# A change to a kernel

A Trainium2 kernel in Tile. Each change is traced through the code before it is run; then its result is given, and at the end why.

## The inputs

From the reference program:

~~~python
kernel_name = 'mk_gnn_resnorm_d1_gnn_128_8f17db'
def setup_inputs(seed: int = 0):
    np.random.seed(seed)
    _w = jnp.asarray
    def _rec_inputs():
        import jax
        import jax.numpy as jnp
        _gk = jax.random.key(seed)
        x = -0.0008691 + 1 * jax.random.normal(jax.random.fold_in(_gk, 1), (50000, 128), jnp.float32)
        _s = jax.random.randint(jax.random.fold_in(_gk, 2), (800000,), 0, 50000, jnp.int32)
        _d = jax.random.randint(jax.random.fold_in(_gk, 3), (800000,), 0, 50000, jnp.int32)
        _loop = jnp.arange(50000, dtype=jnp.int32)
        src = jnp.concatenate([_s, _d, _loop])
        dst = jnp.concatenate([_d, _s, _loop])
        _o = jnp.argsort(dst, stable=True)
        src = src[_o]
        dst = dst[_o]
        edge_type_2 = jax.random.randint(jax.random.fold_in(_gk, 12), (1650000,), 0, 2, jnp.int32)
        return x, src, dst, edge_type_2
    x, src, dst, edge_type_2 = _rec_inputs()
    def _L0_gnn_setup():
        import jax, jax.numpy as jnp
        import numpy as np
        IN_DIM = 128
        OUT_DIM = 128
        N_NODES = 10000
        N_EDGES = 640000
        key = jax.random.key(seed)
        ks = jax.random.split(key, 9)
        X = jax.random.normal(ks[0], (N_NODES, IN_DIM), dtype=jnp.float32)
        edge_index = jax.random.randint(ks[1], (2, N_EDGES), 0, N_NODES, dtype=jnp.int64)
        edge_types = jax.random.randint(ks[2], (N_EDGES,), 0, 2, dtype=jnp.int64)
        s = 1.0 / np.sqrt(IN_DIM)
        W_data = jax.random.uniform(ks[3], (OUT_DIM, IN_DIM), minval=-s, maxval=s, dtype=jnp.float32)
        b_data = jax.random.uniform(ks[4], (OUT_DIM,), minval=-s, maxval=s, dtype=jnp.float32)
        W_control = jax.random.uniform(ks[5], (OUT_DIM, IN_DIM), minval=-s, maxval=s, dtype=jnp.float32)
        b_control = jax.random.uniform(ks[6], (OUT_DIM,), minval=-s, maxval=s, dtype=jnp.float32)
        W_self = jax.random.uniform(ks[7], (OUT_DIM, IN_DIM), minval=-s, maxval=s, dtype=jnp.float32)
        b_self = jax.random.uniform(ks[8], (OUT_DIM,), minval=-s, maxval=s, dtype=jnp.float32)
        return {'X': X, 'edge_index': edge_index, 'edge_types': edge_types, 'W_data': W_data, 'b_data': b_data, 'W_control': W_control, 'b_control': b_control, 'W_self': W_self, 'b_self': b_self}
    _L0_gnn_all = _L0_gnn_setup()
    _L0_gnn_in = {k: v for k, v in _L0_gnn_all.items() if k in ('W_data', 'b_data', 'W_control', 'b_control', 'W_self', 'b_self', )}
    del _L0_gnn_all
    return {
        "x": x,
        "src": src,
        "dst": dst,
        "edge_type_2": edge_type_2,
        "L0_gnn_W_data": _L0_gnn_in["W_data"],
        "L0_gnn_b_data": _L0_gnn_in["b_data"],
        "L0_gnn_W_control": _L0_gnn_in["W_control"],
        "L0_gnn_b_control": _L0_gnn_in["b_control"],
        "L0_gnn_W_self": _L0_gnn_in["W_self"],
        "L0_gnn_b_self": _L0_gnn_in["b_self"],
    }
~~~

## The kernel

This version passes the check below. Parts that the changes do not touch are left out, as marked.

~~~python
import numpy as np
from contextlib import ExitStack
import concourse.bacc as bacc
import concourse.bass as bass
import concourse.tile as tile
from concourse import mybir
from concourse._compat import with_exitstack
from concourse.bass_utils import run_bass_kernel_spmd
from concourse.masks import make_identity
F32 = mybir.dt.float32
BF16 = mybir.dt.bfloat16
I32 = mybir.dt.int32
AF = mybir.ActivationFunctionType
ALU = mybir.AluOpType
AX = mybir.AxisListType
SP = mybir.EngineType.SP
DVE = mybir.EngineType.DVE
ACT = mybir.EngineType.Activation
N = 50000
D = 128
E = 1650000
P = 128
EPS = 1e-5
CH = 128
DST_PAD = 65536
R = 7
W = 36
Q = 4
B = 128
# ... lines 30 to 36 stand in the diff
LAST = REST - (RCH - 1) * CH
assert RCH <= C
GB = 10
# ... lines 40 to 45 stand in the diff
EPAD = NCH * CH
BIG = 16384.0
NB = 125
BLOCKS = N // NB
G = 8
BGROUPS = BLOCKS // G
QB = -(-BLOCKS // P)
assert NB * BLOCKS == N and G * BGROUPS == BLOCKS and (QB * P) % G == 0 and NCH < BIG
# ... lines 54 to 79 stand in the diff
    nc.sync.dma_start(first_i.rearrange("p b q -> p (b q)"), row_bcast(dst_first))
    base = keep.tile([P, BL, 1], F32, name="base")
    nc.vector.tensor_scalar(base, first_i[:, :, 0:1], 0.0, float(N - B), op0=ALU.max, op1=ALU.min)
    nc.vector.memset(base[:, 0:1, :], 0.0)
    nc.vector.memset(base[:, NBLK - 1:, :], float(N - B))
    begin = keep.tile([P, BL, Q], F32, name="begin")
    nc.vector.tensor_tensor(begin, first_i, base.to_broadcast([P, BL, Q]), op=ALU.subtract)
    nc.vector.tensor_scalar(begin, begin, 0.0, float(B - W), op0=ALU.max, op1=ALU.min)
    place_i = keep.tile([1, BL, Q], I32, name="place_i")
    nc.vector.tensor_copy(place_i, begin[0:1, :, :])
    nc.vector.tensor_tensor(begin, begin, base.to_broadcast([P, BL, Q]), op=ALU.add)
    base_i = keep.tile([1, BL], I32, name="base_i")
    nc.vector.tensor_copy(base_i, base[0:1, :, 0])
    shift = keep.tile([1, NBLK], F32, name="shift")
    nc.vector.memset(shift, 0.0)
    nc.vector.tensor_tensor(shift[:, 1:], base[0:1, 1:NBLK, 0], base[0:1, :NBLK - 1, 0], op=ALU.subtract)
    shift_i = keep.tile([1, NBLK], I32, name="shift_i")
    nc.vector.tensor_scalar(shift_i, shift, 0.0, float(B), op0=ALU.max, op1=ALU.min)
# ... lines 98 to 105 stand in the diff
        nc.vector.memset(to_row[:, t, t:t + 1], 1.0)
    bias = keep.tile([3, D], F32, name="bias")
    for i, b in enumerate((c["b_data"], c["b_ctrl"], c["b_self"])):
        nc.scalar.dma_start(bias[i:i + 1, :], row_bcast(b, 1))
    RING = 3
    sums = [keep.tile([P, 3, 2 * B], F32, name=f"sums{i}") for i in range(RING)]
    for t in sums:
# ... lines 113 to 140 stand in the diff
                              skip_runtime_bounds_check_because="it was clamped to this")
    def window(b):
        at = base_of(b)
        xw = stp.tile([B, D], F32, name="xw", bufs=5)
        nc.sync.dma_start(xw, x[bass.ds(at, B), :])
        xT = stp.tile([P, B], F32, name="xT", bufs=5)
        nc.sync.dma_start(xT, x_t[:, bass.ds(at, B)])
# ... lines 148 to 158 stand in the diff
        cnt = ohp.tile([P, Q, 2 * W], BF16, name="cnt")
        with nc.allow_low_precision(reason="whole numbers up to R + 1"):
            whole = [q for q in range(Q) if len(chunks_of(b, q)) == R]
            n = len(whole)
            nc.vector.tensor_reduce(cnt[:, :n, :], ohs[b][:, :n * R, :].rearrange("p (q r) w -> p q w r", r=R),
                                    AX.X, ALU.add)
            for q in steps_of(b):
                if q not in whole:
                    k = chunks_of(b, q)
                    nc.vector.tensor_reduce(cnt[:, q, :], ohs[b][:, k[0]:k[-1] + 1, :].rearrange("p r w -> p w r"),
                                            AX.X, ALU.add)
        cnts[b] = cnt
    SHARE = X // 2
    TURN = SHARE // Q
    RANGE = dict(min_val=0, max_val=N - 1, skip_runtime_bounds_check_because="a node's number")
    def single_rows(b, q):
        if q == 0:
            ys[b] = stp.tile([X, D], F32, name="yx", bufs=AHEAD + 2)
        g, i = divmod(b, GB)
        both = []
# ... lines 179 to 185 stand in the diff
                dma.dma_start(ys[b][row:row + 1, :], x[bass.ds(node, 1), :])
    def products(b, q):
        g, i = divmod(b, GB)
        acc = ps.tile([P, 3, W], F32, name="acc")
        ks = chunks_of(b, q)
        for k in ks:
            if k == C:
                r, y = X, ys.pop(b)
            else:
                r = LAST if b == NBLK - 1 and k == RCH - 1 else P
# ... lines 196 to 202 stand in the diff
            nc.tensor.matmul(acc[:, 2, :], to_row[:, t, :], cnts[b][:, q, t * W:(t + 1) * W],
                             start=t == 0, stop=t == 1)
        accs[b, q] = acc
    def add(b, q):
        at = nc.values_load(place_i[0:1, b, q:q + 1], engines=[DVE], min_val=0, max_val=B - W,
                            skip_runtime_bounds_check_because="it was clamped to this")
        part = sums[b % RING][:, :, bass.ds(at, W)]
        nc.vector.tensor_tensor(part, accs.pop((b, q)), part, op=ALU.add)
    def take_over(b):
        at = nc.values_load(shift_i[0:1, b:b + 1], engines=[ACT], min_val=0, max_val=B,
                            skip_runtime_bounds_check_because="it was clamped to this")
        nc.scalar.copy(sums[b % RING][:, :, :B], sums[(b - 1) % RING][:, :, bass.ds(at, B)])
    def layer(b):
        a = sums[b % RING]
        po = ps_o.tile([B, D], F32, name="po")
        nc.tensor.matmul(po, xTs.pop(b), c["wselfT"], start=True, stop=False)
        nc.tensor.matmul(po, a[0:3, 2, :B], bias, start=False, stop=False)
        for t in range(2):
            nc.tensor.matmul(po, a[:, t, :B], c["wmsgT"][:, t * D:(t + 1) * D], start=False, stop=t == 1)
        pos[b] = po
    def moments(b):
        h = stp.tile([B, D], F32, name="h")
        nc.vector.scalar_tensor_tensor(h, pos.pop(b), 0.0, xws.pop(b), op0=ALU.max, op1=ALU.add)
        st = stp.tile([B, 6], F32, name="st")
        nc.vector.bn_stats(st, h)
        mv = stp.tile([B, 2], F32, name="mv")
        nc.vector.bn_aggr(mv, st)
        sd = stp.tile([B, 1], F32, name="sd")
        nc.scalar.activation(sd, mv[:, 1:2], AF.Sqrt, bias=c["eps"][:B, :])
        hs[b], mvs[b], sds[b] = h, mv, sd
    def store(b):
        mv = mvs.pop(b)
        rstd = stp.tile([B, 1], F32, name="rstd")
        nc.vector.reciprocal(rstd, sds.pop(b))
        o = stp.tile([B, D], F32, name="o")
# ... lines 238 to 243 stand in the diff
        for b in range(3):
            window(b)
# ... lines 246 to 267 stand in the diff
                    moments(b - 1)
                if q == 0 and b + AHEAD < NBLK:
# ... lines 270 to 285 stand in the diff
    nc.vector.tensor_reduce(gap[:, 0:1], shift, AX.X, ALU.min)
    nc.vector.tensor_reduce(gap[:, 1:2], shift, AX.X, ALU.max)
# ... lines 288 to 298 stand in the diff
    nc.vector.tensor_copy(c["bad"], total)
def general(ctx, tc, c, x, src, dst, etype, out):
    nc = tc.nc
    ident, eps, wmsgT, wselfT = c["ident"], c["eps"], c["wmsgT"], c["wselfT"]
    const = ctx.enter_context(tc.tile_pool(name="gen", bufs=1))
    dram = ctx.enter_context(tc.tile_pool(name="dram", bufs=1, space=bass.MemoryType.DRAM))
    table = dram.tile([N, 2 * D], F32, name="table")
    cext = dram.tile([2, NCH], F32, name="cext")
    bounds = dram.tile([2, QB * P], I32, name="bounds")
    node = const.tile([P, NB], F32, name="node")
    nc.gpsimd.iota(node, pattern=[[1, NB]], base=0, channel_multiplier=0,
                   allow_small_or_imprecise_dtypes=True)
    base = const.tile([P, BLOCKS], F32, name="base")
    nc.gpsimd.iota(base, pattern=[[NB, BLOCKS]], base=0, channel_multiplier=0,
                   allow_small_or_imprecise_dtypes=True)
    bmsg = const.tile([P, 2, D], F32, name="bmsg")
    bself = const.tile([P, D], F32, name="bself")
    nc.sync.dma_start(bmsg[:, 0, :], row_bcast(c["b_data"]))
    nc.sync.dma_start(bmsg[:, 1, :], row_bcast(c["b_ctrl"]))
    nc.sync.dma_start(bself, row_bcast(c["b_self"]))
    first_t = const.tile([1, QB * P], I32, name="first_t")
    last_t = const.tile([1, QB * P], I32, name="last_t")
    most_t = const.tile([1, QB * P // G], I32, name="most_t")
    with tc.tile_pool(name="tab", bufs=2) as tab, \
            tc.tile_pool(name="rng", bufs=2) as rng, \
            tc.tile_pool(name="rng1", bufs=1) as rng1, \
            tc.tile_pool(name="tab_ps", bufs=2, space=bass.MemoryType.PSUM) as tab_ps:
        cmm = rng1.tile([P, 2, CPP], F32, name="cmm")
        dst_c = dst.rearrange("(p c e) -> p c e", p=P, e=CH)
        PART = 26
        for c0 in range(0, CPP, PART):
            c1 = min(c0 + PART, CPP)
            d_sb = rng.tile([P, PART, CH], I32, name="d_sb")
            nc.scalar.dma_start(d_sb[:, :c1 - c0, :], dst_c[:, c0:c1, :])
            nc.vector.tensor_reduce(cmm[:, 0, c0:c1], d_sb[:, :c1 - c0, :], AX.X, ALU.min)
            nc.vector.tensor_reduce(cmm[:, 1, c0:c1], d_sb[:, :c1 - c0, :], AX.X, ALU.max)
        nc.scalar.dma_start(cext.rearrange("m (p c) -> p m c", p=P), cmm)
        lo = rng1.tile([P, QB], F32, name="lo")
        hi = rng1.tile([P, QB], F32, name="hi")
        nc.gpsimd.iota(lo, pattern=[[P * NB, QB]], base=0, channel_multiplier=NB,
                       allow_small_or_imprecise_dtypes=True)
        nc.vector.tensor_scalar(hi, lo, float(NB), None, op0=ALU.add)
        PIECES = 8
        W = NCH // PIECES
        part_f = rng1.tile([P, QB, PIECES], F32, name="part_f")
        part_l = rng1.tile([P, QB, PIECES], F32, name="part_l")
        for i in range(PIECES):
            ext = rng.tile([P, 2, W], F32, name="ext")
            for m in range(2):
                nc.scalar.dma_start(ext[:, m, :], row_bcast(cext[m, i * W:(i + 1) * W]))
            num_f = rng.tile([P, W], F32, name="num_f")
            nc.gpsimd.iota(num_f, pattern=[[1, W]], base=i * W - int(BIG), channel_multiplier=0,
                           allow_small_or_imprecise_dtypes=True)
            num_l = rng.tile([P, W], F32, name="num_l")
            nc.gpsimd.iota(num_l, pattern=[[1, W]], base=i * W + 1, channel_multiplier=0,
                           allow_small_or_imprecise_dtypes=True)
            for q in range(QB):
                s_f = rng.tile([P, W], F32, name="s_f")
                nc.vector.scalar_tensor_tensor(s_f, ext[:, 1, :], lo[:, q:q + 1], num_f,
                                               op0=ALU.is_ge, op1=ALU.mult)
                nc.vector.tensor_reduce(part_f[:, q, i:i + 1], s_f, AX.X, ALU.min)
                s_l = rng.tile([P, W], F32, name="s_l")
                nc.vector.scalar_tensor_tensor(s_l, ext[:, 0, :], hi[:, q:q + 1], num_l,
                                               op0=ALU.is_lt, op1=ALU.mult)
                nc.vector.tensor_reduce(part_l[:, q, i:i + 1], s_l, AX.X, ALU.max)
        fl = rng1.tile([P, 2, QB], F32, name="fl")
        nc.vector.tensor_reduce(fl[:, 0, :], part_f, AX.X, ALU.min)
        nc.vector.tensor_reduce(fl[:, 1, :], part_l, AX.X, ALU.max)
        fl_i = rng1.tile([P, 2, QB], I32, name="fl_i")
        nc.vector.tensor_scalar(fl_i[:, 0, :], fl[:, 0, :], BIG, None, op0=ALU.add)
        nc.vector.tensor_copy(fl_i[:, 1, :], fl[:, 1, :])
        with nc.allow_non_contiguous_dma(reason="a few numbers"):
            for m in range(2):
                nc.scalar.dma_start(bounds[m].rearrange("(q p) -> p q", p=P), fl_i[:, m, :])
        nc.scalar.dma_start(first_t, bounds[0:1, :])
        nc.scalar.dma_start(last_t, bounds[1:2, :])
        span = rng1.tile([1, QB * P], F32, name="span")
        nc.vector.tensor_tensor(span, last_t, first_t, op=ALU.subtract)
        nc.vector.tensor_reduce(most_t, span.rearrange("o (g j) -> o g j", j=G), AX.X, ALU.max)
        J = 10
        rows = P * J
        def messages(x_sb, y_sb, np_, js):
            for j0 in range(0, js, 2):
# ... lines 382 to 386 left out
                nc.scalar.copy(xT[:, :n, :np_], pt[:, :n, :np_])
                py = tab_ps.tile([P, 2, 2 * D], F32, name="py")
                for j in range(n):
                    nc.tensor.matmul(py[:np_, j, :], xT[:, j, :np_], wmsgT, start=True, stop=True)
                    nc.vector.tensor_tensor(y_sb[:np_, j0 + j, :], py[:np_, j, :],
                                            bmsg[:np_].rearrange("p t d -> p (t d)"), op=ALU.add)
        for r0 in range(0, N, rows):
            n = min(rows, N - r0)
            np_, js = (P, J) if n == rows else (n, 1)
# ... lines 396 to 404 left out
    grp = ctx.enter_context(tc.tile_pool(name="grp", bufs=2))
    idxp = ctx.enter_context(tc.tile_pool(name="idxp", bufs=G))
    ohp = ctx.enter_context(tc.tile_pool(name="ohp", bufs=2))
    gat = ctx.enter_context(tc.tile_pool(name="gat", bufs=2 * U))
    ps = ctx.enter_context(tc.tile_pool(name="ps", bufs=2, space=bass.MemoryType.PSUM))
    ps_t = ctx.enter_context(tc.tile_pool(name="ps_t", bufs=2, space=bass.MemoryType.PSUM))
    CHUNK_OK = "the search for it gives no other number"
    def unit(first, lo_col, acc_ps, started):
        def load(ap, name):
            t = idxp.tile([P, U], I32, name=name)
            nc.sync.dma_start(t, ap[bass.ds(first * CH, U * CH)].rearrange("(p k) -> p k", k=U))
            return t
        s, t, d = load(src, "s"), load(etype, "t"), load(dst, "d")
        ctl = idxp.tile([P, U], F32, name="ctl")
        nc.vector.tensor_scalar(ctl, t, 0.0, None, op0=ALU.not_equal)
        idx = idxp.tile([P, U], I32, name="idx")
        nc.vector.scalar_tensor_tensor(idx, s, 2.0, ctl, op0=ALU.mult, op1=ALU.add)
        rel = idxp.tile([P, U], F32, name="rel")
        nc.vector.tensor_scalar(rel, d, lo_col, None, op0=ALU.subtract)
        oh = ohp.tile([P, U, NB], F32, name="oh")
        nc.vector.tensor_tensor(oh, rel[:, :, None].to_broadcast([P, U, NB]),
                                node[:, None, :].to_broadcast([P, U, NB]), op=ALU.is_equal)
        for k in range(U):
            y = gat.tile([P, D], F32, name="y")
            nc.gpsimd.indirect_dma_start(
                out=y, out_offset=None, in_=table_rows,
                in_offset=bass.IndirectOffsetOnAxis(ap=idx[:, k:k + 1], axis=0))
            nc.tensor.matmul(acc_ps, oh[:, k, :], y, start=not started and k == 0, stop=k == U - 1)
    with tc.For_i(0, BGROUPS, 1) as g:
        x_g = grp.tile([NB, G, D], F32, name="x_g")
        nc.scalar.dma_start(x_g, x[bass.ds(g * (G * NB), G * NB), :].rearrange("(j p) d -> p j d", p=NB))
        lo_g = grp.tile([P, G], F32, name="lo_g")
        nc.vector.tensor_copy(lo_g, base[:, bass.ds(g * G, G)])
        acc = grp.tile([NB, G, D], F32, name="acc")
        for j in range(G):
            first = nc.values_load(first_t[0:1, bass.ds(g * G + j, 1)], engines=[SP], min_val=0,
                                   max_val=NCH - U, skip_runtime_bounds_check_because=CHUNK_OK)
            px = ps_t.tile([P, NB], F32, name="px")
            nc.tensor.transpose(px, x_g[:, j, :], ident[:NB, :NB])
            xT_b = grp.tile([P, NB], F32, name="xT_b")
            nc.scalar.copy(xT_b, px)
            pa = ps.tile([NB, D], F32, name="pa")
            nc.tensor.matmul(pa, xT_b, wselfT, start=True, stop=False)
            unit(first, lo_g[:, j:j + 1], pa, True)
            nc.vector.tensor_tensor(acc[:, j, :], pa, bself[:NB, :], op=ALU.add)
        most = nc.values_load(most_t[0:1, bass.ds(g, 1)], min_val=-NCH, max_val=NCH,
                              skip_runtime_bounds_check_because=CHUNK_OK)
        with tc.If(most > U):
            with tc.For_i(0, G, 1) as j:
                lo_j = grp.tile([P, 1], F32, name="lo_j")
                nc.vector.tensor_copy(lo_j, lo_g[:, bass.ds(j, 1)])
                b = g * G + j
                f = nc.values_load(first_t[0:1, bass.ds(b, 1)], min_val=0, max_val=NCH - U,
                                   skip_runtime_bounds_check_because=CHUNK_OK)
                e = nc.values_load(last_t[0:1, bass.ds(b, 1)], min_val=0, max_val=NCH - U,
                                   skip_runtime_bounds_check_because=CHUNK_OK)
                with tc.For_i(f + U, e, U) as c:
                    pr = ps.tile([NB, D], F32, name="pr")
                    c = nc.s_assert_within(c, 0, NCH - U, skip_runtime_bounds_check_because=CHUNK_OK)
                    unit(c, lo_j, pr, False)
                    nc.vector.tensor_tensor(acc[:, bass.ds(j, 1), :], acc[:, bass.ds(j, 1), :],
                                            pr[:, None, :], op=ALU.add)
        h = grp.tile([NB, G, D], F32, name="h")
        nc.vector.scalar_tensor_tensor(h, acc, 0.0, x_g, op0=ALU.max, op1=ALU.add)
        mv = grp.tile([NB, G, 2], F32, name="mv")
        for j in range(G):
            st = grp.tile([NB, 6], F32, name="st")
            nc.vector.bn_stats(st, h[:, j, :])
            nc.vector.bn_aggr(mv[:, j, :], st)
        sd = grp.tile([NB, G], F32, name="sd")
        nc.scalar.activation(sd, mv[:, :, 1], AF.Sqrt, bias=eps[:NB, :])
        rstd = grp.tile([NB, G], F32, name="rstd")
        nc.vector.reciprocal(rstd, sd)
        o = grp.tile([NB, G, D], F32, name="o")
        for j in range(G):
            nc.vector.tensor_scalar(o[:, j, :], h[:, j, :], mv[:, j, 0:1], rstd[:, j:j + 1],
                                    op0=ALU.subtract, op1=ALU.mult)
        nc.sync.dma_start(out[bass.ds(g * (G * NB), G * NB), :].rearrange("(j p) d -> p j d", p=NB), o)
@with_exitstack
def gnn_resnorm(
    ctx: ExitStack,
    tc: tile.TileContext,
    x: bass.AP,
    x_t: bass.AP,
# ... lines 489 to 494 stand in the diff
    dst: bass.AP,
    etype: bass.AP,
    w_data: bass.AP,
    b_data: bass.AP,
    w_ctrl: bass.AP,
    b_ctrl: bass.AP,
    w_self: bass.AP,
    b_self: bass.AP,
    out: bass.AP,
):
    nc = tc.nc
    const = ctx.enter_context(tc.tile_pool(name="const", bufs=1))
    ident = const.tile([P, P], F32, name="ident")
    make_identity(nc, ident)
    eps = const.tile([P, 1], F32, name="eps")
    nc.vector.memset(eps, EPS)
    wmsgT = const.tile([P, 2 * D], F32, name="wmsgT")
    wselfT = const.tile([P, D], F32, name="wselfT")
    with tc.tile_pool(name="wts", bufs=2) as wts, \
            tc.tile_pool(name="wts_ps", bufs=2, space=bass.MemoryType.PSUM) as wts_ps:
        for w, o in ((w_data, wmsgT[:, :D]), (w_ctrl, wmsgT[:, D:]), (w_self, wselfT)):
            w_sb = wts.tile([P, D], F32, name="w_sb")
            nc.scalar.dma_start(w_sb, w)
            pw = wts_ps.tile([P, D], F32, name="pw")
            nc.tensor.transpose(pw, w_sb, ident)
            nc.scalar.copy(o, pw)
    bad = const.tile([1, 1], I32, name="bad")
# ... lines 522 to 530 stand in the diff
_FLOATS = ["x", "L0_gnn_W_data", "L0_gnn_b_data", "L0_gnn_W_control", "L0_gnn_b_control",
           "L0_gnn_W_self", "L0_gnn_b_self"]
def kernel(**inputs):
    arrays = {k: np.ascontiguousarray(inputs[k], dtype=np.float32) for k in _FLOATS}
    for k, pad in (("src", 0), ("dst", DST_PAD), ("edge_type_2", 0)):
# ... lines 536 to 555 stand in the diff
    r = run_bass_kernel_spmd(nc, [{f"in_{k}": a for k, a in arrays.items()}], core_ids=[0])
    return r.results[0]["out_0"]
~~~

## The check

Each version is built for the chip and then run in the instruction-level simulator with its race detector on. The run must end, and the outputs must be finite and agree with the reference within bounds. A version can fail by a data race, a semaphore race, a deadlock, NaN or inf, wrong values, a read of memory that it has not written, or a refusal by the build. The simulator fills memory that was never written with NaN and refuses most reads of bytes that still belong to an earlier tile. Tile gives a tile its slot at its first write; tiles of one tag take their slots in the order in which the code first writes them, while other ready work may be reordered; a deadlock over slots is found when the kernel is built. The race detector takes semaphore waits and drains, with what follows from them, as order. Queue order serves between TensorE's matmuls and transposes, except in the row-tile case below; on another engine it does not order a compute instruction's write after an earlier compute instruction's read, whatever the distance. It also counts as data races, when nothing orders them, two engines on one PSUM bank and 32-partition quadrant, reads included; two matmuls from different row tiles of one tiling mode into one bank and quadrant; and two Pool instructions in which different Q7 cores both read or both write the same 16 partitions, the cores being counted from each operand's start partition. A wait on an engine's compute instruction covers its earlier compute instructions. Most reads of SBUF or PSUM bytes last written under another tensor's name are refused, padding included.

## Change 1, to the kernel above

~~~diff
--- before.py
+++ after.py
@@ -30,7 +30,8 @@
 C = R * Q
 X = 96
 C1 = C + 1
-BE = C * CH + X
+F = 22
+BE = C * CH + Q * F + X
 NBLK = -(-E // BE)
 REST = E - (NBLK - 1) * BE
 RCH = -(-REST // CH)
@@ -40,6 +41,8 @@
 GROUPS = -(-NBLK // GB)
 GC = GB * C1
 AHEAD = 2
+RAHEAD = 5
+LOOP = 1024.0
 U = 35
 CPP = -(-(-(-E // CH) + U) // P)
 NCH = CPP * P
@@ -54,26 +57,38 @@
 TBL = GROUPS * GB
 def row_bcast(ap, n=P):
     return bass.AP(tensor=ap.tensor, offset=ap.offset, ap=[[0, n], *ap.ap])
-def straight(ctx, tc, c, x, x_t, src_t, dst_t, etype_t, src_x, dst_first, out):
+def straight(ctx, tc, c, x, x_t, src_t, dst_t, etype_t, src_f, dst_f, etype_f, src_x, dst_first, out):
     nc = tc.nc
     keep = ctx.enter_context(tc.tile_pool(name="keep", bufs=1))
     keep_ps = ctx.enter_context(tc.tile_pool(name="keep_ps", bufs=1, space=bass.MemoryType.PSUM))
     eds = ctx.enter_context(tc.tile_pool(name="eds", bufs=2))
     ohp = ctx.enter_context(tc.tile_pool(name="ohp", bufs=AHEAD + 1))
     gat = ctx.enter_context(tc.tile_pool(name="gat", bufs=70))
+    fil = ctx.enter_context(tc.tile_pool(name="fil", bufs=2))
     stp = ctx.enter_context(tc.tile_pool(name="stp", bufs=3))
     ps = ctx.enter_context(tc.tile_pool(name="ps", bufs=4, space=bass.MemoryType.PSUM))
-    ps_o = ctx.enter_context(tc.tile_pool(name="ps_o", bufs=2, space=bass.MemoryType.PSUM))
-    idx_g, d_g, t_g, one_g, col_g = {}, {}, {}, {}, {}
-    stats = keep.tile([P, 2, GROUPS], F32, name="stats")
+    ps_r = ctx.enter_context(tc.tile_pool(name="ps_r", bufs=1, space=bass.MemoryType.PSUM))
+    ps_l = ctx.enter_context(tc.tile_pool(name="ps_l", bufs=1, space=bass.MemoryType.PSUM))
+    ps_o = ctx.enter_context(tc.tile_pool(name="ps_o", bufs=1, space=bass.MemoryType.PSUM))
+    loads = {}
+    col_g, rk_g, v_g, cb_g, one_g = {}, {}, {}, {}, {}
+    stats = keep.tile([P, 2, 2, GROUPS], F32, name="stats")
+    loops = keep.tile([P, GROUPS], F32, name="loops")
+    one_s = {}
     def load_edges(g):
         t = eds.tile([1, GB * X], I32, name="one_g")
         nc.sync.dma_start(t, src_x[None, g * GB * X:(g + 1) * GB * X])
-        one_g[g] = t
-        for name, a, of in (("idx_g", src_t, idx_g), ("d_g", dst_t, d_g), ("t_g", etype_t, t_g)):
-            t = eds.tile([P, GC], I32, name=name)
-            nc.sync.dma_start(t, a[:, g * GC:(g + 1) * GC])
-            of[g] = t
+        one_s[g] = t
+        loads[g] = {}
+        for name, a in (("s", src_t), ("d", dst_t), ("t", etype_t)):
+            t = eds.tile([P, GB, C1], I32, name=name, bufs=1)
+            nc.sync.dma_start(t.rearrange("p b c -> p (b c)"), a[:, g * GC:(g + 1) * GC])
+            loads[g][name] = t
+        for name, a in (("sf", src_f), ("df", dst_f), ("tf", etype_f)):
+            t = eds.tile([P, GB, Q, F], I32, name=name, bufs=1)
+            nc.sync.dma_start(t.rearrange("p b q f -> p (b q f)"),
+                              row_bcast(a[g * GB * Q * F:(g + 1) * GB * Q * F]))
+            loads[g][name] = t
     load_edges(0)
     BL = TBL
     first_i = keep.tile([P, BL, Q], I32, name="first_i")
@@ -98,8 +113,23 @@
     num = keep.tile([P, 2 * W], F32, name="num")
     nc.gpsimd.iota(num, pattern=[[1, 2 * W]], base=0, channel_multiplier=0,
                    allow_small_or_imprecise_dtypes=True)
-    num_ps = keep_ps.tile([P, 2 * W], F32, name="num_ps")
+    FILL = Q * F + C
+    small = keep_ps.tile([P, 2 * W + F + 2 * FILL + 2], F32, name="small")
+    num_ps, rank_no_ps = small[:, :2 * W], small[:, 2 * W:2 * W + F]
+    lists = [small[:, 2 * W + F + i * FILL:][:, :FILL] for i in range(2)]
+    sums_at = [small[:Q * F, 2 * W + F + 2 * FILL + i:][:, :1] for i in range(2)]
     nc.vector.tensor_copy(num_ps, num)
+    ones_b = keep.tile([P, P], BF16, name="ones_b")
+    nc.vector.memset(ones_b, 1.0)
+    below = keep.tile([P, P], BF16, name="below")
+    nc.gpsimd.affine_select(out=below, in_=ones_b, pattern=[[1, P]], compare_op=ALU.is_gt, fill=0.0,
+                            base=0, channel_multiplier=-1)
+    rank_no = keep.tile([P, F], F32, name="rank_no")
+    nc.vector.tensor_scalar(rank_no, num[:, :F], -LOOP, None, op0=ALU.add)
+    nc.vector.tensor_copy(rank_no_ps, rank_no)
+    node_no = keep.tile([Q * F, 2 * P], F32, name="node_no")
+    nc.gpsimd.iota(node_no, pattern=[[1, 2 * P]], base=0, channel_multiplier=0,
+                   allow_small_or_imprecise_dtypes=True)
     to_row = keep.tile([P, 2, P], BF16, name="to_row")
     nc.vector.memset(to_row, 0.0)
     for t in range(2):
@@ -113,28 +143,133 @@
         nc.vector.memset(t, 0.0)
         nc.vector.memset(t[0:3, 2, :], 1.0)
         nc.vector.memset(t[0:2, 2, :], 0.0)
-    def columns(g):
-        d, t = d_g.pop(g), t_g.pop(g)
-        rel = eds.tile([P, GC], F32, name="rel")
-        first = begin[:, g * GB:(g + 1) * GB, :]
-        rel_b, d_b = (a.rearrange("p (b c) -> p b c", c=C1) for a in (rel, d))
-        nc.vector.tensor_tensor(rel_b[:, :, :C].rearrange("p b (q r) -> p b q r", r=R),
-                                d_b[:, :, :C].rearrange("p b (q r) -> p b q r", r=R),
-                                first[:, :, :, None].to_broadcast([P, GB, Q, R]), op=ALU.subtract)
-        nc.vector.tensor_tensor(rel_b[:, :, C:], d_b[:, :, C:], first[:, :, Q - 1:], op=ALU.subtract)
-        col = eds.tile([P, GC], F32, name="col_g")
+    def columns_of(d, t, first, name):
+        rel = eds.tile(list(d.shape), F32, name="rel" + name, bufs=1)
+        for r, a, f in first(rel, d):
+            nc.vector.tensor_tensor(r, a, f, op=ALU.subtract)
+        col = eds.tile(list(d.shape), F32, name="col" + name, bufs=1 if name else 2)
         nc.vector.tensor_scalar(col, t, 0.0, float(W), op0=ALU.not_equal, op1=ALU.mult)
         nc.vector.tensor_tensor(col, col, rel, op=ALU.add)
-        chk = eds.tile([P, GC], F32, name="chk")
+        return col, rel
+    def check(d, rel, at, name):
+        chk = eds.tile(list(d.shape), F32, name="chk" + name, bufs=1)
         nc.vector.scalar_tensor_tensor(chk, d, float(DST_PAD), rel, op0=ALU.is_lt, op1=ALU.mult)
-        nc.vector.tensor_reduce(stats[:, 0, g:g + 1], chk, AX.X, ALU.min)
-        nc.vector.tensor_reduce(stats[:, 1, g:g + 1], chk, AX.X, ALU.max)
-        col_g[g] = col
+        axes = AX.XY if len(d.shape) == 3 else AX.XYZ
+        nc.vector.tensor_reduce(at[0], chk, axes, ALU.min)
+        nc.vector.tensor_reduce(at[1], chk, axes, ALU.max)
+    def packed(src, col, name):
+        lim = eds.tile(list(col.shape), F32, name="lim" + name, bufs=1)
+        nc.vector.tensor_scalar(lim, col, 0.0, float(P - 1), op0=ALU.max, op1=ALU.min)
+        v = eds.tile(list(col.shape), F32, name="v" + name)
+        nc.vector.scalar_tensor_tensor(v, src, float(P), lim, op0=ALU.mult, op1=ALU.add)
+        return v
+    def columns(g):
+        a = loads.pop(g)
+        first = begin[:, g * GB:(g + 1) * GB, :]
+        steps = "p b (q r) -> p b q r"
+        def first_of(rel, d):
+            yield (rel[:, :, :C].rearrange(steps, r=R), d[:, :, :C].rearrange(steps, r=R),
+                   first[:, :, :, None].to_broadcast([P, GB, Q, R]))
+            yield rel[:, :, C:], d[:, :, C:], first[:, :, Q - 1:]
+        def first_of_f(rel, d):
+            yield rel, d, first[:, :, :, None].to_broadcast([P, GB, Q, F])
+        h = eds.tile([P, GB, Q, R + 1], BF16, name="h_loop", bufs=1)
+        nc.vector.memset(h, 0.0)
+        nc.vector.tensor_tensor(h[:, :, :, :R], a["s"][:, :, :C].rearrange(steps, r=R),
+                                a["d"][:, :, :C].rearrange(steps, r=R), op=ALU.is_equal)
+        rank = ps_r.tile([P, GB * Q, R + 1], F32, name="rank")
+        hs_ = h.rearrange("p b q r -> p (b q) r")
+        nc.tensor.matmul(rank, below, hs_, start=True, stop=False)
+        for r in range(R):
+            nc.tensor.matmul(rank[:, :, r + 1:], ones_b, hs_[:, :, r:r + 1].to_broadcast([P, GB * Q, R - r]),
+                             start=False, stop=r == R - 1)
+        col, rel = columns_of(a["d"], a["t"], first_of, "")
+        check(a["d"], rel, [stats[:, 0, m, g:g + 1] for m in range(2)], "")
+        col_f, rel_f = columns_of(a["df"], a["tf"], first_of_f, "_f")
+        check(a["df"], rel_f, [stats[:, 1, m, g:g + 1] for m in range(2)], "_f")
+        v = packed(a["s"], col, "")
+        v_f = packed(a["sf"], col_f, "_f")
+        cb = eds.tile([P, GB, C], F32, name="cb")
+        nc.vector.tensor_scalar(cb, a["t"][:, :, :C], 0.0, float(P), op0=ALU.not_equal, op1=ALU.mult)
+        nc.vector.tensor_tensor(cb, cb, a["d"][:, :, :C], op=ALU.add)
+        nc.vector.tensor_tensor(cb, cb, base[:, g * GB:(g + 1) * GB, :].to_broadcast([P, GB, C]), op=ALU.subtract)
+        rk = eds.tile([P, GB, C], F32, name="rk")
+        nc.vector.scalar_tensor_tensor(rk.rearrange(steps, r=R), h[:, :, :, :R], -LOOP,
+                                       rank.rearrange("p (b q) r -> p b q r", q=Q)[:, :, :, :R],
+                                       op0=ALU.mult, op1=ALU.add)
+        n = (min((g + 1) * GB, NBLK - 1) - g * GB) * Q
+        nc.vector.tensor_reduce(loops[:, g:g + 1], rank[:, :n, R:], AX.XY, ALU.min)
+        stay = eds.tile([P, GB, C], F32, name="stay")
+        nc.vector.scalar_tensor_tensor(stay, rk, F - LOOP, v[:, :, :C], op0=ALU.is_ge, op1=ALU.mult)
+        col_g[g], rk_g[g], v_g[g], cb_g[g], one_g[g] = col, rk, (stay, v_f), cb, a
+    def fill(b):
+        g, i = divmod(b, GB)
+        if i == 0:
+            columns(g)
+        if b == NBLK - 1:
+            idxs[b] = one_g[g]["s"][:, i, :]
+            return
+        stay, v_f = v_g[g]
+        two = lists[b % 2]
+        vf, cb = two[:, :Q * F], two[:, Q * F:]
+        nc.vector.tensor_copy(vf, v_f[:, i].rearrange("p q f -> p (q f)"))
+        nc.vector.tensor_copy(cb, cb_g[g][:, i, :])
+        m = fil.tile([P, C, F], F32, name="m")
+        nc.vector.tensor_tensor(m, rk_g[g][:, i, :, None].to_broadcast([P, C, F]),
+                                rank_no_ps[:, None, :].to_broadcast([P, C, F]), op=ALU.is_equal)
+        new = fil.tile([P, C, F], F32, name="new")
+        nc.vector.tensor_tensor(new.rearrange("p (q r) f -> p q r f", r=R), m.rearrange("p (q r) f -> p q r f", r=R),
+                                vf.rearrange("p (q f) -> p q f", f=F)[:, :, None, :].to_broadcast([P, Q, R, F]),
+                                op=ALU.mult)
+        v = fil.tile([P, C], F32, name="v_new")
+        nc.vector.tensor_reduce(v, new, AX.X, ALU.add)
+        vi = fil.tile([P, C], I32, name="vi")
+        nc.vector.tensor_tensor(vi, v, stay[:, i, :], op=ALU.add)
+        idx = fil.tile([P, C], I32, name="idx", bufs=RAHEAD + 2)
+        nc.vector.tensor_single_scalar(idx, vi, 7, op=ALU.logical_shift_right)
+        nc.vector.scalar_tensor_tensor(col_g[g][:, i, :C], idx, -float(P), vi, op0=ALU.mult, op1=ALU.add)
+        idxs[b] = idx
+        old = fil.tile([P, C, F], F32, name="old")
+        nc.vector.tensor_tensor(old, m, cb[:, :, None].to_broadcast([P, C, F]), op=ALU.mult)
+        by = fil.tile([P, Q, F], BF16, name="by")
+        with nc.allow_low_precision(reason="whole numbers below 256, one of them not 0"):
+            nc.vector.tensor_reduce(by, old.rearrange("p (q r) f -> p q f r", r=R), AX.X, ALU.add)
+        bys[b] = by
+    def left_out_columns(b):
+        if b < NBLK - 1:
+            pc = sums_at[b % 2]
+            nc.tensor.matmul(pc, bys.pop(b).rearrange("p q f -> p (q f)"), ones_b[:, 0:1], start=True, stop=True)
+            pcs[b] = pc
+    def left_out_matrix(b):
+        if b < NBLK - 1:
+            z = fil.tile([Q * F, 2, P], BF16, name="z", bufs=RAHEAD + 1)
+            at = fil.tile([Q * F, 1], F32, name="at")
+            nc.vector.tensor_copy(at, pcs.pop(b))
+            nc.vector.tensor_scalar(z.rearrange("p t n -> p (t n)"), node_no, at, None, op0=ALU.is_equal)
+            zs[b] = z
+    def left_out_numbers(b):
+        if b < NBLK - 1:
+            z = zs.pop(b)
+            pl = ps_l.tile([P, 3, P], F32, name="pl")
+            nc.tensor.matmul(pl[:, :2, :].rearrange("p t n -> p (t n)"), ones_b[:Q * F, :],
+                             z.rearrange("p t n -> p (t n)"), start=True, stop=True)
+            for t in range(2):
+                nc.tensor.matmul(pl[:, 2, :], to_row[:Q * F, t, :], z[:, t, :], start=t == 0, stop=t == 1)
+            pls[b] = pl
+    def left_out_rows(b):
+        if b < NBLK - 1:
+            rows = pls[b][:, :2, :B]
+            nc.vector.tensor_tensor(rows, rows, xTs[b][:, None, :].to_broadcast([P, 2, B]), op=ALU.mult)
+    def add_left_out(b):
+        if b < NBLK - 1:
+            part = sums[b % RING][:, :, :B]
+            nc.vector.tensor_tensor(part, pls.pop(b)[:, :, :B], part, op=ALU.add)
     def chunks_of(b, q):
         n = C1 if b < NBLK - 1 else RCH if b < NBLK else 0
         return range(q * R, max(q * R, min((q + 1) * R if q < Q - 1 else C1, n)))
     def steps_of(b):
         return [q for q in range(Q) if len(chunks_of(b, q))]
+    idxs, bys, pcs, zs, pls = {}, {}, {}, {}, {}
     ohs, cnts, ys, accs, xws, xTs, pos, hs, mvs, sds = {}, {}, {}, {}, {}, {}, {}, {}, {}, {}
     def base_of(b):
         return nc.values_load(base_i[0:1, b:b + 1], engines=[SP], min_val=0, max_val=N - B,
@@ -148,11 +283,9 @@
         xws[b], xTs[b] = xw, xT
     def onehot(b):
         g, i = divmod(b, GB)
-        if i == 0:
-            columns(g)
         n = C1 if b < NBLK - 1 else RCH
         oh = ohp.tile([P, C1, 2 * W], F32, name="oh")
-        nc.vector.tensor_tensor(oh[:, :n, :], col_g[g][:, i * C1:i * C1 + n, None].to_broadcast([P, n, 2 * W]),
+        nc.vector.tensor_tensor(oh[:, :n, :], col_g[g][:, i, :n, None].to_broadcast([P, n, 2 * W]),
                                 num_ps[:, None, :].to_broadcast([P, n, 2 * W]), op=ALU.is_equal)
         ohs[b] = oh
     def counts(b):
@@ -179,7 +312,7 @@
         for j, (eng, dma) in enumerate(((SP, nc.sync), (ACT, nc.scalar))):
             at = j * SHARE + q * TURN
             _, nodes = nc.values_load_multi_w_load_instructions(
-                one_g[g][0:1, i * X + at:i * X + at + TURN], engines=[eng], **RANGE)
+                one_s[g][0:1, i * X + at:i * X + at + TURN], engines=[eng], **RANGE)
             both.append([(dma, at + k, node) for k, node in enumerate(nodes)])
         for pair in zip(*both):
             for dma, row, node in pair:
@@ -196,7 +329,7 @@
                 y = gat.tile([P, D], F32, name="y")
                 nc.gpsimd.indirect_dma_start(
                     out=y[:r], out_offset=None, in_=x,
-                    in_offset=bass.IndirectOffsetOnAxis(ap=idx_g[g][:r, i * C1 + k:i * C1 + k + 1], axis=0))
+                    in_offset=bass.IndirectOffsetOnAxis(ap=idxs[b][:r, k:k + 1], axis=0))
             nc.tensor.matmul(acc[:, :2, :].rearrange("p t w -> p (t w)"), y[:r], ohs[b][:r, k, :],
                              start=k == ks[0], stop=k == ks[-1])
         for t in range(2):
@@ -238,6 +371,10 @@
         nc.vector.tensor_scalar(o, hs.pop(b), mv[:, 0:1], rstd, op0=ALU.subtract, op1=ALU.mult)
         nc.sync.dma_start(out[bass.ds(base_of(b), B), :], o)
     with tc.manual_schedule():
+        for b in range(RAHEAD):
+            fill(b)
+            left_out_columns(b)
+            left_out_matrix(b)
         for b in range(AHEAD):
             onehot(b)
             counts(b)
@@ -246,22 +383,30 @@
         for b in range(AHEAD):
             for q in range(Q):
                 single_rows(b, q)
+        left_out_numbers(0)
+        left_out_rows(0)
         for b in range(NBLK + 1):
             if b + 3 < NBLK:
                 window(b + 3)
             g, i = divmod(b, GB)
-            if i == GB // 2 and g + 1 < GROUPS:
+            if i == 1 and g + 1 < GROUPS:
                 load_edges(g + 1)
             if b > 0:
                 add(b - 1, steps_of(b - 1)[-1])
                 if b < NBLK:
                     take_over(b)
+            if b < NBLK:
+                add_left_out(b)
             qs = steps_of(b)
             for q in range(Q):
                 if q in qs:
                     products(b, q)
                 if q == 0 and b > 0:
                     layer(b - 1)
+                if q == 1:
+                    left_out_numbers(b + 1)
+                if q == 3:
+                    left_out_columns(b + RAHEAD)
                 if q in qs[:-1]:
                     add(b, q)
                 if q == 0 and b > 0:
@@ -270,16 +415,25 @@
                     onehot(b + AHEAD)
                 if q == 1 and b > 0:
                     store(b - 1)
+                if q == 1 and b + AHEAD < NBLK:
+                    counts(b + AHEAD)
+                if q == 2:
+                    left_out_rows(b + 1)
+                    if b + RAHEAD < NBLK:
+                        fill(b + RAHEAD)
+                if q == 3:
+                    left_out_matrix(b + RAHEAD)
                 if b + AHEAD < NBLK - 1:
                     single_rows(b + AHEAD, q)
-                if q == 1 and b + AHEAD < NBLK:
-                    counts(b + AHEAD)
     ones = keep.tile([P, 1], F32, name="ones")
     nc.vector.memset(ones, 1.0)
     mm = keep.tile([P, 2], F32, name="mm")
-    nc.vector.tensor_reduce(mm[:, 0:1], stats[:, 0, :], AX.X, ALU.min)
-    nc.vector.tensor_reduce(mm[:, 1:2], stats[:, 1, :], AX.X, ALU.max)
-    bad = keep.tile([P, 2], F32, name="bad")
+    nc.vector.tensor_reduce(mm[:, 0:1], stats[:, :, 0, :], AX.XY, ALU.min)
+    nc.vector.tensor_reduce(mm[:, 1:2], stats[:, :, 1, :], AX.XY, ALU.max)
+    bad = keep.tile([P, 3], F32, name="bad")
+    least = keep.tile([P, 1], F32, name="least")
+    nc.vector.tensor_reduce(least, loops, AX.X, ALU.min)
+    nc.vector.tensor_scalar(bad[:, 2:3], least, float(F), None, op0=ALU.is_lt)
     nc.vector.tensor_scalar(bad[:, 0:1], mm[:, 0:1], 0.0, None, op0=ALU.is_lt)
     nc.vector.tensor_scalar(bad[:, 1:2], mm[:, 1:2], float(W), None, op0=ALU.is_ge)
     gap = keep.tile([1, 3], F32, name="gap")
@@ -288,11 +442,11 @@
     nc.vector.tensor_scalar(gap[:, 0:1], gap[:, 0:1], 0.0, None, op0=ALU.is_lt)
     nc.vector.tensor_scalar(gap[:, 1:2], gap[:, 1:2], float(B), None, op0=ALU.is_gt)
     pb = ps_o.tile([B, D], F32, name="po")
-    nc.tensor.matmul(pb[:2, 0:1], bad, ones, start=True, stop=True)
-    both = keep.tile([2, 1], F32, name="both")
-    nc.vector.tensor_copy(both, pb[:2, 0:1])
+    nc.tensor.matmul(pb[:3, 0:1], bad, ones, start=True, stop=True)
+    both = keep.tile([3, 1], F32, name="both")
+    nc.vector.tensor_copy(both, pb[:3, 0:1])
     pc = ps_o.tile([B, D], F32, name="po")
-    nc.tensor.matmul(pc[:1, 0:1], both, ones[:2, 0:1], start=True, stop=True)
+    nc.tensor.matmul(pc[:1, 0:1], both, ones[:3, 0:1], start=True, stop=True)
     nc.vector.tensor_copy(gap[:, 2:3], pc[:1, 0:1])
     total = keep.tile([1, 1], F32, name="total")
     nc.vector.tensor_reduce(total, gap, AX.X, ALU.add)
@@ -489,6 +643,9 @@
     src_t: bass.AP,
     dst_t: bass.AP,
     etype_t: bass.AP,
+    src_f: bass.AP,
+    dst_f: bass.AP,
+    etype_f: bass.AP,
     src_x: bass.AP,
     dst_first: bass.AP,
     src: bass.AP,
@@ -522,9 +679,10 @@
     c = dict(ident=ident, eps=eps, wmsgT=wmsgT, wselfT=wselfT, bad=bad,
              b_data=b_data, b_ctrl=b_ctrl, b_self=b_self)
     with ExitStack() as own:
-        straight(own, tc, c, x, x_t, src_t, dst_t, etype_t, src_x, dst_first, out)
+        straight(own, tc, c, x, x_t, src_t, dst_t, etype_t, src_f, dst_f, etype_f, src_x,
+                 dst_first, out)
     found = nc.values_load(bad, min_val=0, max_val=4 * P,
-                           skip_runtime_bounds_check_because="a count of at most 2 * P + 2")
+                           skip_runtime_bounds_check_because="a count of at most 3 * P + 2")
     with tc.If(found > 0):
         with ExitStack() as own:
             general(own, tc, c, x, src, dst, etype, out)
@@ -536,20 +694,30 @@
         a = np.asarray(inputs[k], dtype=np.int32)
         arrays[k] = np.pad(a, (0, EPAD - E), constant_values=pad)
         a = np.pad(a, (0, TBL * BE - E), constant_values=pad).reshape(TBL, BE)
+        step = R * CH + F
+        steps = a[:, :Q * step].reshape(TBL, Q, step)
         cols = np.full((TBL, C1 * CH), pad, np.int32)
-        cols[:, :BE] = a
+        cols[:, :C * CH] = steps[:, :, :R * CH].reshape(TBL, C * CH)
+        cols[:, C * CH:C * CH + X] = a[:, Q * step:]
+        fills = np.ascontiguousarray(steps[:, :, R * CH:])
+        firsts = steps[:, :, 0].copy()
+        cols[NBLK - 1] = a[NBLK - 1, :C1 * CH]
+        fills[NBLK - 1] = pad
+        firsts[NBLK - 1] = a[NBLK - 1, [q * R * CH for q in range(Q)]]
         arrays[k + "_t"] = np.ascontiguousarray(cols.reshape(TBL * C1, CH).T)
+        arrays[k + "_f"] = fills.reshape(-1)
         if k == "src":
-            arrays["src_x"] = np.ascontiguousarray(a[:, C * CH:].reshape(-1))
+            arrays["src_x"] = np.ascontiguousarray(a[:, Q * step:].reshape(-1))
         if k == "dst":
-            arrays["dst_first"] = np.ascontiguousarray(a[:, [q * R * CH for q in range(Q)]].reshape(-1))
+            arrays["dst_first"] = np.ascontiguousarray(firsts.reshape(-1))
     arrays["x_t"] = np.ascontiguousarray(arrays["x"].T)
     nc = bacc.Bacc("TRN2", target_bir_lowering=False, num_devices=1)
     ap = {k: nc.dram_tensor(f"in_{k}", a.shape, mybir.dt.from_np(a.dtype), kind="ExternalInput").ap()
           for k, a in arrays.items()}
     out = nc.dram_tensor("out_0", (N, D), F32, kind="ExternalOutput").ap()
     with tile.TileContext(nc) as tc:
-        gnn_resnorm(tc, ap["x"], ap["x_t"], ap["src_t"], ap["dst_t"], ap["edge_type_2_t"], ap["src_x"], ap["dst_first"], ap["src"],
+        gnn_resnorm(tc, ap["x"], ap["x_t"], ap["src_t"], ap["dst_t"], ap["edge_type_2_t"], ap["src_f"], ap["dst_f"],
+                    ap["edge_type_2_f"], ap["src_x"], ap["dst_first"], ap["src"],
                     ap["dst"], ap["edge_type_2"],
                     ap["L0_gnn_W_data"], ap["L0_gnn_b_data"], ap["L0_gnn_W_control"],
                     ap["L0_gnn_b_control"], ap["L0_gnn_W_self"], ap["L0_gnn_b_self"], out)
~~~

### Trace

1. The hunks, in order.
   - Constants: `F = 22`, and `BE` gains `Q * F`. `RAHEAD` and `LOOP` are new.
   - Pools: `fil` is added, `ps_r` and `ps_l` take one bank each, and `ps_o` drops from 2 to 1.
   - `load_edges`: six arrays in bufs=1 tags, with `one_s` holding the single-row indices.
   - Constants on chip: PSUM tile `small` replaces `num_ps`; `ones_b`, `below`, `rank_no` and `node_no` are new.
   - `columns` is rewritten with loop ranks. `fill` and five `left_out_*`/`add_left_out` functions are new.
   - `onehot` and the gathers read rewritten columns and `idxs`.
   - The main loop places the new calls. The final check has three columns. The host repacks the arrays.

2. Sizes. BE = 28·128 + 88 + 96 = 3768. 1650000/3768 gives NBLK = 438, and REST = 1650000 − 437·3768 = 3384. RCH = 27 and LAST = 56, so `assert RCH <= C` holds (27 ≤ 28). GROUPS = 44 and TBL = 440. On the host, `step` = 918 and `a[:, Q*step:]` has 3768 − 3672 = 96 columns, which is X. `C1 * CH` = 3712 ≤ 3768, so the last row's copy fits, and its 3384 edges lie inside it.

3. PSUM. `small` has 72 + 22 + 2·116 + 2 = 328 floats, 1312 bytes, one bank. `rank` is 40·8 = 320 floats and `pl` is 384, one bank each. Banks: 1 + 4 (`acc`) + 1 + 1 + 1 = 8. The weight pool `wts_ps` is closed by its `with` before `straight`. The total is exactly 8 and fits.

4. SBUF, in bytes per partition.
   - `keep` and `const`: about 43,600.
   - `eds`: `one_g` 7,680; s, d, t 3,480; sf, df, tf 10,560; rel pair 4,680; col pair 5,840; chk and lim pairs 9,360; v pair 9,360; h 640; cb, rk, stay 6,720. Sum 58,320.
   - `ohp` 26,784, `gat` 35,840, `fil` about 19,700, `stp` about 10,500.

   The sum is about 195,000 against about 212,800, which leaves more than 5 KiB.

5. Is the rank right? `affine_select` keeps entries where column j minus partition p is positive, so `below` counts loops on lower partitions. The later matmuls add the whole of chunk r to slots r+1 to 7. Slot 7 ends as the step's total, because h's slot 7 was set to 0. The first matmul covers all 320 elements with start, so the later partial writes add to set bits. `rank[:, :n, R:]` reads that total. For g = 43, n = (437 − 430)·4 = 28, which leaves out the last block.

6. Does the replacement keep the sum? A loop of rank f has rk = f − 1024 and matches `rank_no`. For rank below 22, `stay` is 0 and `new` supplies fill edge (q, f). Other edges keep v, since rk ≥ −1002. Packed values are at most about 6.4 million, below 2^24, so fp32 and the int32 conversion are exact. The shift by 7 and the `-P` multiply unpack them. Pad edges have src 0 and dst 65536, so they are not loops. `lim` would alter their column, but only the last block and the tail of chunk C hold pads. The last block returns before the rewrite, and chunk C's column is outside `[:, i, :C]`. This closes.

7. Left-out loops. `by` holds type·128 + d − base, at most 255, exact in bf16, one term per (q, f). The sum over partitions lands in `sums_at` as [88, 1]. `z` marks the node, and `pl[:, t, n]` is its count on every partition. Multiplying by `xTs[b]` gives the message sum, and `to_row` puts counts on rows 0 and 1. Partition 2's bias ones receive 0. The second start in the bank clears bits only, by the Trainium skill's PSUM page, so the finished counts survive.

8. Could fewer than 22 loops break it? Each node has one added loop in about 33 edges, so 896 edges hold about 27, with a spread near 0.9. Over about 1750 steps the minimum is near 24. A shortage would set `bad[:, 2:3]` and run `general`. The widest step, 918 + 96 edges, spans about 31 nodes against W = 36, several spreads away. That check also leads to `general`.

9. Operand rules. Can a Vector instruction take two PSUM inputs? `m` reads `rk_g` and `rank_no_ps`, `new` reads m and `vf`, `old` reads m and `cb`, and `rows` reads `pl` and xT. Each has one. All PSUM writes are fp32. `by` is reduced inside `allow_low_precision`. `affine_select` and iota touch SBUF only.

10. Access dimensions. `rk`'s `scalar_tensor_tensor` has three free dimensions, but b and q merge: h has steps 32 and 8, and the output 28 and 7. The `_f` tiles are contiguous. `new` is a `tensor_tensor` with three, as in the 3-D layout. `AX.XYZ` matches the 4-D `chk_f`. Whether the builder merges dimensions is not printed; this leaves a small risk of refusal.

11. Slots of the bufs=1 edge tiles. `load_edges(g+1)` runs at b = 10g+1; `columns(g)` ran at b = 10g−5, so its reads are past. `columns(g+1)` comes at b = 10g+5, after the load. The last block keeps `one_g[43]["s"]`, and no later load exists. `one_g` has two slots, and at b = 10g+1 `single_rows` is already in group g. `col`, `rk`, `cb`, `stay` and `v_f` have two slots: at b = 10g+5, group g−1 has no reader left.

12. Per-block slots. `idx` has 7 and live blocks are b to b+5, six. `z` has 6 and at most five are live. `pl` has one: `add_left_out(b)` opens iteration b, and `left_out_numbers(b+1)` follows at q = 1. `xT` stays at five: b−1 to b+3, and `left_out_rows(b+1)` reads one already loaded. Dictionary order holds: `fill(b+5)` at q = 2, columns then matrix at q = 3. At b = 436 and 437 the `NBLK - 1` guards stop everything.

13. Can the queues wait in a ring? PE order is products(b,0), layer(b−1), products(b,1), numbers(b+1), products(b,2), perhaps rank, products(b,3), columns(b+5). Vector order is add(b−1,3), `add_left_out(b)`, add(b,0), moments, onehot(b+2), add(b,1), store(b−1), counts(b+2), add(b,2), rows, fill, matrix. Numbers waits on `add_left_out(b)`, already earlier. Rank waits on h, and `rk` waits on rank; neither depends on products(b,3). With one `po`, layer(b) waits on moments(b−1), an iteration back. No cycle.

14. Does the matmul into `small` race with Vector reads of `num_ps` or `lists`? They share a bank and quadrants. All are slices of one tile, and Tile orders same-bank pairs of two engines within a tensor. No accumulation is open in that bank, so start harms nothing. All slices are written before reading, under one name.

15. Final check. `bad` has all three columns written, `pb[:3]` feeds `both`, and the second `po` waits for the first's copy. The count is at most 386, under 512.

16. No fault was found. The riskiest new access is the matmul into `sums_at` inside the bank that Vector reads constantly. The declaration `small = keep_ps.tile(...)` closes it, since one tensor gives Tile the order. The remaining doubt is a builder rule on dimensions or reduction axes. The forecast is a pass.

Verdict before the run: it passes the check (chance of passing: 77 in 100).

### Result

The version passed the check. It also gave the right result on a Trainium2 chip.

## Why change 1 passed

A near version deadlocked:

~~~text
DeadlockException: Deadlock detected!
Tile by_291 (needed by I-292, InstTensorReduce from kernel.py::236) is waiting for a slot of tag 'by' (without tag= or offset=, a tile's tag is its name) of pool 'fil' (bufs=2); all of that tag's slots are held by by_257, by_274.
[cut]
~~~

From that version to this one:

~~~diff
--- before.py
+++ after.py
@@ -243,5 +243,5 @@
     def left_out_matrix(b):
         if b < NBLK - 1:
-            z = fil.tile([Q * F, 2, P], BF16, name="z")
+            z = fil.tile([Q * F, 2, P], BF16, name="z", bufs=RAHEAD + 1)
             at = fil.tile([Q * F, 1], F32, name="at")
             nc.vector.tensor_copy(at, pcs.pop(b))
@@ -374,4 +374,6 @@
         for b in range(RAHEAD):
             fill(b)
+            left_out_columns(b)
+            left_out_matrix(b)
         for b in range(AHEAD):
             onehot(b)
@@ -382,11 +384,6 @@
             for q in range(Q):
                 single_rows(b, q)
-        left_out_columns(0)
-        left_out_matrix(0)
         left_out_numbers(0)
         left_out_rows(0)
-        for b in range(1, RAHEAD):
-            left_out_columns(b)
-            left_out_matrix(b)
         for b in range(NBLK + 1):
             if b + 3 < NBLK:
~~~

The prologue is where this could most easily have broken. `fill(b)` writes `by` with `nc.vector.tensor_reduce(by, ...)`, and `by` comes from `fil`, which has `bufs=2`. Only the matmul in `left_out_columns(b)` reads it.

The near version ran `fill` for all five blocks of `range(RAHEAD)` first, with `left_out_columns(0)` below that loop. The message agrees: `by_291`, needed by I-292, an InstTensorReduce, waits while `by_257` and `by_274` hold tag `by`.

This version calls `left_out_columns(b)` and `left_out_matrix(b)` right after each `fill(b)`, so each `by` has its reader before the next fill. That leaves `z` for blocks 0 to 4, five tiles, written before `left_out_numbers(0)`. `bufs=RAHEAD + 1` gives six slots. With the default two, `z` would likely have run out next (not run). In the main loop `left_out_columns(b + RAHEAD)` follows `fill(b + RAHEAD)`, so one `by` is pending.

The rule comes from the message and the code: if a slot's last reader has to wait for work that `tc.manual_schedule()` puts behind the write that needs the slot again, the build deadlocks; write the reader before that write, or give the tag more `bufs`.

The trace in hindsight. The forecast was right, but no step counted `by`, the tag that failed in the near version. Step 12 did close the `z` count ("`z` has 6 and at most five are live"), and step 13 traced the main loop's queues but not the prologue.

Two statements are false. Step 6 says "only the last block and the tail of chunk C hold pads"; table rows 438 and 439 (`TBL` 440, `NBLK` 438) hold pads too, and those blocks never run. Step 12 says that at b = 436 and 437 the guards "stop everything"; `NBLK - 1` is 437, so `add_left_out(436)` still runs.

The build settles step 10's doubt about dimensions and axes, which rested on unprinted builder rules.

To carry over. When a kernel under a manual schedule gains a lookahead, count for each tag the tiles written in the prologue before their last reader, and compare with its `bufs`; moving the reader earlier can shift the need to the next tag, as from `by` to `z`.
